# A change to a kernel

A Trainium2 kernel in raw Bass. Each change is traced through the code before it is run; then its result is given, and at the end why.

## The inputs

From the reference program:

~~~python
kernel_name = 'mk_adaln_d2_jaxref_r4_6d61d8'
~~~

The reference program's inputs, by name, type and shape:

~~~text
L0_attn_query: float32 [4, 2048, 256]
L0_attn_Wq: float32 [256, 256]
L0_attn_bq: float32 [256]
L0_attn_Wk: float32 [256, 256]
L0_attn_bk: float32 [256]
L0_attn_Wv: float32 [256, 256]
L0_attn_bv: float32 [256]
L0_attn_Wo: float32 [256, 256]
L0_attn_bo: float32 [256]
L0_attn_proj: float32 [16, 64, 16]
L0_ffn_Wr: float32 [48, 256]
L0_ffn_W1: float32 [48, 4, 256, 256]
L0_ffn_b1: float32 [48, 4, 256]
L0_ffn_W2: float32 [48, 4, 256, 64]
L0_ffn_b2: float32 [48, 4, 64]
L0_c: float32 [4, 256]
L0_wmod: float32 [256, 1536]
L1_attn_A_log: float32 [16, 256]
L1_attn_B: float32 [16, 256]
L1_attn_C: float32 [256, 16]
L1_attn_D: float32 [256]
L1_ffn_W_r: float32 [256, 256]
L1_ffn_W_k: float32 [256, 256]
L1_ffn_W_v: float32 [256, 256]
L1_ffn_mu_r: float32 [256]
L1_ffn_mu_k: float32 [256]
L1_c: float32 [4, 256]
L1_wmod: float32 [256, 1536]
~~~

## The kernel

This version passes the check below. Parts that the changes do not touch are left out, as marked.

~~~python
from contextlib import ExitStack
from itertools import chain, islice
import concourse.bass as bass
from concourse import mybir
F32 = mybir.dt.float32
BF16 = mybir.dt.bfloat16
I32 = mybir.dt.int32
U16 = mybir.dt.uint16
ALU = mybir.AluOpType
ACT = mybir.ActivationFunctionType
AX_X = mybir.AxisListType.X
P = 128
B, N, D = 4, 2048, 256
# ... lines 14 to 19 left out
BG = TB // G
H, J = 16, 64
DH = D // H
NPAIR = H // 2
VW = DH + 1
EX, S4, M, K4 = 48, 4, 256, 64
CAP = int(1.5 * T / EX)
CT = CAP // P
# ... lines 28 to 33 left out
ROW = D + EX
# ... lines 35 to 45 left out
        self.sem, self.n = sem, 0
# ... lines 47 to 54 left out
    def sem(self, name, stack=None):
        return (stack or self.stack).enter_context(self.nc.semaphore(name))
# ... lines 57 to 60 left out
def view(ap, *dims, at=0):
    return bass.AP(ap.tensor, ap.offset + at, [list(ap.ap[0]), *[list(d) for d in dims]])
# ... lines 63 to 79 left out
    c.ident = c.sbuf("ident", [P, P])
# ... lines 81 to 116 left out
    order = []
    def steps(name, i, n, ends_open=False):
        for part in range(n):
# ... lines 120 to 165 left out
def attention(c, a, x, hrow, logits_dram, logit_tops, mod_drams, mods_stored, acc):
    nc = c.nc
    pe, act, dve, pool, sp = nc.tensor, nc.scalar, nc.vector, nc.gpsimd, nc.sync
    ps = c.ps
# ... lines 170 to 173 left out
    with ExitStack() as st:
        used = []
        def sem(name):
            used.append(c.sem(name, st))
            return used[-1]
# ... lines 179 to 259 left out
        rows = [((0, P), (P, P))] * 4 + [((0, EX),)]
# ... lines 261 to 272 left out
        def load_proj(engine, heads):
            engine.wait_ge(blocks_cleared, 1)
            for h in heads:
                at = h % (H // KH) * DH
                engine.dma_start(blocks[h % 2 * J:h % 2 * J + J, h // 2, at:at + DH], a["L0_attn_proj"][h]).then_inc(ld_proj, 16)
# ... lines 278 to 322 left out
        def turn_weight(n):
            pe.wait_ge(ld_weight[n], 16 * len(rows[n]))
# ... lines 325 to 339 left out
        def pe_setup():
# ... lines 341 to 352 left out
            for i, section in enumerate((SA, CA)):
                for k in range(KH):
                    at = (i * KH + k) * B
# ... lines 356 to 427 left out
        order = attention_order()
        first_use, emptied = {}, []
        for name, part, i in order:
# ... lines 431 to 449 left out
        def work_emptied(step, n=0):
            at = first_use[step] + n - 2
# ... lines 452 to 454 left out
        def pool_program():
# ... lines 456 to 464 left out
            for name, part, i in order:
# ... lines 466 to 496 left out
                elif name == "router" and 2 <= part <= 5:
# ... lines 498 to 510 left out
                    if part == (2 if i < NG - 1 else 5):
                        pool.tensor_tensor(xr[:, i % 2], xr[:, i % 2], view(igb_row[:, b % 2, :], [0, G], [1, D]), ALU.mult).then_inc(x1_scaled, 1)
# ... lines 513 to 543 left out
        def pe_program():
            pe_setup()
            for step in order:
# ... lines 547 to 560 left out
                if name == "key":
                    s = i % 2
                    if part == 0:
                        pe.wait_ge(normed, i + 1)
                        for k in range(KH):
                            bank = ps[work(step, k)]
# ... lines 567 to 570 left out
                    elif part in (1, 2, 3):
                        if part == 1:
                            pe.wait_ge(hT_ready, 2 * i + 2)
                        for n, (w, half) in enumerate({1: ((wk, 0), (wk, 1)), 2: ((wq, 0),), 3: ((wq, 1),)}[part]):
                            bank = ps[work(step, n)]
# ... lines 576 to 579 left out
                    elif part in (4, 5):
                        bank = ps[work(step)]
                        pe.wait_ge(*work_emptied(step))
                        for t in range(2):
                            at = (2 * (part - 4) + t) * P
# ... lines 585 to 588 left out
                    else:
                        bank = ps[work(step)]
                        pe.wait_ge(squares, 2 * i + part - 5)
                        pe.wait_ge(*work_emptied(step))
                        for t in range(G):
                            for k in range(KH):
                                at = t * H + k * (H // KH)
# ... lines 596 to 609 left out
                elif name == "key_sums":
                    if part == 1:
# ... lines 612 to 614 left out
                        pe.transpose(ps[SUM][0:H, 0:P], stabs[:, 0, :], c.ident[:, :]).then_inc(sums_pe, 1)
# ... lines 616 to 621 left out
                    elif part == 3:
                        pe.wait_ge(sums_dve, 8 * i + 6)
                        pe.wait_ge(sums_act, 5 * i + 2)
                        for t in range(TB):
                            pe.wait_ge(factored, TB * i + t + 1)
                            pe.wait_ge(ek_ready, TB * i + t + 1)
                            for pair in range(NPAIR):
                                at = 64 * (pair % 2)
# ... lines 630 to 636 left out
                        for pair in range(NPAIR):
                            at = 64 * (pair % 2)
# ... lines 639 to 654 left out
                elif name == "query_turn":
                    if part == 0:
                        pe.wait_ge(eq_ready, i + 1)
                    bank = ps[work(step)]
# ... lines 659 to 687 left out
                elif (name, part) == ("router", 6):
                    pe.wait_ge(h2_mod, i + 1)
                    for k in range(KH):
                        bank = ps[work(step, k)]
# ... lines 692 to 695 left out
                elif (name, part) == ("router", 7):
                    pe.wait_ge(h2T_ready, 2 * i + 2)
                    bank = ps[work(step)]
# ... lines 699 to 702 left out
        def act_program():
            act_setup()
            for step in order:
# ... lines 706 to 709 left out
                if name == "key":
# ... lines 711 to 724 left out
                    elif part in (2, 3):
                        m_, at = part - 2, i % BG * 512
# ... lines 727 to 731 left out
                    elif part in (6, 7):
                        at = i % BG * G
# ... lines 734 to 736 left out
                        act.activation(diag[:, 7 - part, at:at + G, :].rearrange("p t h -> p (t h)"),
                                       ps[work(step)][:, 0:G * H], ACT.Copy).then_inc(diag_ready, 1)
# ... lines 739 to 752 left out
                elif (name, part) == ("key_sums", 3):
                    act.wait_ge(sums_pe, 6 * i + 4)
                    act.activation(kvT[0:2 * VW, :], ps[SUM][0:2 * VW, :], ACT.Copy).then_inc(sums_act, 1)
# ... lines 756 to 761 left out
                elif name == "query_turn":
# ... lines 763 to 765 left out
                    act.activation(eT[:, s, 4 * part:4 * part + 4, :].rearrange("p a n -> p (a n)"), ps[work(step)][:, :],
                                   ACT.Copy).then_inc(eT_ready, 1)
                elif (name, part) == ("query_finish", 0):
# ... lines 769 to 771 left out
                    act.activation(oT[:, s].rearrange("p k n -> p (k n)"), ps[FIN][:, 0:D], ACT.Copy).then_inc(oT_ready, 1)
                elif (name, part) == ("router", 6):
                    if i:
                        act.wait_ge(logits_mm, i)
                    for k in range(KH):
                        act.wait_ge(h2_turned, 2 * i + k + 1)
                        act.activation(h2T[:, k, :], ps[work(step, k)][:, :], ACT.Copy).then_inc(h2T_ready, 1)
                elif (name, part) == ("router", 7):
# ... lines 780 to 783 left out
                    act.activation(lg[:, :], ps[work(step)][0:EX, :], ACT.Copy).then_inc(lg_ready, 1)
        def dve_program():
# ... lines 786 to 811 left out
            for step in order:
# ... lines 813 to 829 left out
                elif name == "key" and part in (4, 5):
# ... lines 831 to 836 left out
                    dve.tensor_tensor(v[:, vt:vt + 2, :, 0:DH], ps[work(step)][:, :].rearrange("p (t h d) -> p t h d", t=2, h=H),
                                      view(bv_row[:, :], [0, 2], [DH, H], [1, DH]), ALU.add).then_inc(v_ready, 1)
# ... lines 839 to 852 left out
                elif name == "key_sums":
# ... lines 854 to 856 left out
                    elif part == 1:
# ... lines 858 to 862 left out
                        dve.tensor_scalar(stabs[0:H, 2, :], c.ident[0:H, 0:H], stabs[0:H, 1, 0:1], None, ALU.mult).then_inc(sums_dve, 1)
# ... lines 864 to 900 left out
                elif (name, part) == ("query_out", 0):
# ... lines 902 to 905 left out
                    dve.scalar_tensor_tensor(out=u[:, s], in0=ps[SUM][:, 0:H * VW].rearrange("p (h d) -> p h d", d=VW), scalar=RATIO,
                                             in1=view(f_q[:, i % TB, :], [1, H], [0, VW]), op0=ALU.mult, op1=ALU.mult).then_inc(u_ready, 1)
# ... lines 908 to 942 left out
CONV_CH = 8
CONV_Q = D // 4 // CONV_CH
# ... lines 945 to 948 left out
def experts(c, a, logits_dram, logit_tops, hrow, acc, idx_dram, conv, kernel_dram):
    nc = c.nc
    pe, act, dve, pool, sp = nc.tensor, nc.scalar, nc.vector, nc.gpsimd, nc.sync
    W1, b1, W2, b2 = (a[f"L0_ffn_{n}"] for n in ("W1", "b1", "W2", "b2"))
    ps = c.ps
    SK = S4 * KH
    PW = RADIX * EG
    NW, NX = 3, 6
    MC = D // 4
    CH = CONV_CH
    I16 = mybir.dt.int16
    TURN, SEL, HID, LIST, OUT, BACK = 0, 1, (2, 3, 4), 5, 6, 7
    with ExitStack() as st:
        used = []
        def sem(name):
            used.append(c.sem(name, st))
            return used[-1]
# ... lines 966 to 980 left out
        b2T = sb("b2_columns", [P, KH, EX])
        w1 = sb("w1", [P, NW, SK, M])
        w2 = sb("w2", [P, NW, SK, K4])
        xg = sb("gathered", [P, NX, CT, ROW])
        late = sb("late", [P, 2 * SK * CAP + 3 * CT * D + 4 * KH * CAP])
        hT = late[:, 0:2 * SK * CAP].rearrange("p (s i n) -> p s i n", s=2, i=SK)
        at_y = 2 * SK * CAP
        y = late[:, at_y:at_y + 3 * CT * D].rearrange("p (s t d) -> p s t d", s=3, t=CT)
        at_yT = at_y + 3 * CT * D
        yT = late[:, at_yT:at_yT + 2 * KH * CAP].rearrange("p (s k n) -> p s k n", s=2, k=KH)
        at_xgT = at_yT + 2 * KH * CAP
        xgT = late[:, at_xgT:at_xgT + 2 * KH * CAP].rearrange("p (s k n) -> p s k n", s=2, k=KH)
        w_tok = xg[:, :, :, :].rearrange("p a b r -> p (a b r)")[:, 0:NT * EX].rearrange("p (n e) -> p n e", e=EX)
        b1n = hot_lo[:, 0].rearrange("p a w n -> p (a w n)").bitcast(F32)[:, 0:3 * P].rearrange("p (i m) -> p i m", i=3)
        b2n = hot_lo[0:EX, 1].rearrange("p a w n -> p (a w n)").bitcast(F32)[:, 0:D]
# ... lines 996 to 1004 left out
        top_diag = sb("top_diagonal", [EX, EX])
        nrep = sb("minus_tops", [P, EX])
        rz = sb("inverse_sums", [P, EX])
# ... lines 1008 to 1023 left out
        a4, b4, c4 = sb("a_log_by_state", [P, MC]), sb("b_by_state", [P, MC]), sb("c_by_state", [P, MC])
        minus_b4 = sb("minus_b_by_state", [P, MC])
        steps = sb("steps", [P, P + 1])
        back = sb("steps_back", [P, 1])
        odd = sb("odd", [P, 1], I32)
        back_sign = sb("back_sign", [P, 1])
        zeros = sb("tap_zeros", [P, 2, P])
        into, outof, tile_power, quarter, d4 = (conv[n] for n in ("into", "outof", "tile_power", "quarter", "d_by_quarter"))
# ... lines 1032 to 1037 stand in the diff
        hot_ready, compacted, masked_ready, index_ready = (sem(n) for n in ("hot_ready", "compacted", "masked_ready", "index_ready"))
        xg_turned, xgT_ready, hidden_mm, h_ready, out_mm = (sem(n) for n in ("xg_turned", "xgT_ready", "hidden_mm", "h_ready", "expert_mm"))
        yT_ready, y_turned, y_ready = sem("yT_ready"), sem("y_turned"), sem("y_ready")
        tops_ready, tops_spread, row_tops, exp_ready, exp_turned, exp_stored = (
# ... lines 1042 to 1045 left out
        conv_made, conv_signs, into_exp, exponents, powers, signed_powers = (
            sem(n) for n in ("conv_made", "conv_signs", "into_exp", "exponents", "powers", "signed_powers"))
# ... lines 1048 to 1057 left out
        def chs_of(q):
            return slice(q * CH, q * CH + CH)
        def conv_part(e):
            part = e - CONV_FROM
            if 0 <= part < 4:
                return "into", part
# ... lines 1064 to 1069 stand in the diff
            step = c.pool_step
            top = 4.0 ** (LEVELS - 1)
            for two in range(2):
                for key in range(2):
# ... lines 1074 to 1106 left out
            pool.memset(quarter[:, :], 1.0)
# ... lines 1108 to 1112 left out
            pool.affine_select(out=quarter[:, :], in_=quarter[:, :], compare_op=ALU.is_ge, fill=0.0,
                               base=0, pattern=[[-32, 4]], channel_multiplier=1).then_inc(step.sem, 1)
            pool.wait_ge(step.sem, step.up())
            pool.affine_select(out=quarter[:, :], in_=quarter[:, :], compare_op=ALU.is_ge, fill=0.0,
                               base=31, pattern=[[32, 4]], channel_multiplier=-1).then_inc(conv_made, 1)
# ... lines 1118 to 1122 left out
            def conv_steps(e):
                kind, q = conv_part(e - 1)
                if kind == "into":
                    if q == 0:
                        pool.wait_ge(ld_conv, 16 * 14)
# ... lines 1128 to 1130 left out
                        pool.tensor_scalar(minus_b4[:, :], b4[:, :], -1.0, None, ALU.mult).then_inc(step.sem, 1)
# ... lines 1132 to 1135 left out
                elif kind == "octet":
                    chs = chs_of(q)
                    pw = outof[:, chs, :]
                    pool.wait_ge(powers, q + 1)
# ... lines 1140 to 1146 stand in the diff
                    pool.tensor_tensor(outof[:, chs, :], view(a4[:, chs], [1, CH], [0, P + 1]),
                                       view(steps[:, :], [0, CH], [1, P + 1]), ALU.mult).then_inc(exponents, 1)
            def fetch(e):
                pool.wait_ge(ld_idx, 16 * (e // EG + 1))
                if e >= NX:
                    pool.wait_ge(y_ready, e - NX + 1)
                for k in range(CT):
                    pool.indirect_dma_start(
                        out=xg[:, e % NX, k, :], out_offset=None, in_=hrow,
                        in_offset=bass.IndirectOffsetOnAxis(idx[:, e // EG % 2, e % EG, k:k + 1], 0)).then_inc(gathered[e % NX], 16)
            def scatter(e):
                pool.wait_ge(y_ready, e + 1)
# ... lines 1159 to 1167 left out
            for e in range(EX + 2):
                if e + 3 < EX:
# ... lines 1170 to 1173 left out
        def sp_program():
            for g in range(NGROUP):
                sp.dma_start(expert_logits[:, g, :], logits_dram[g * EG:(g + 1) * EG, :].rearrange("e (k n) -> (e k) n", n=CHUNK)).then_inc(ld_logits[g], 16)
            sp.wait_ge(conv_made, 1)
            with nc.allow_non_contiguous_dma(reason="four thousand words"):
                for g in range(4):
                    sp.dma_start(a4[32 * g:32 * g + NS, :], a["L1_attn_A_log"][:, g * MC:(g + 1) * MC]).then_inc(ld_conv, 16)
                    sp.dma_start(b4[32 * g:32 * g + NS, :], a["L1_attn_B"][:, g * MC:(g + 1) * MC]).then_inc(ld_conv, 16)
                    sp.dma_start(c4[32 * g:32 * g + NS, :], a["L1_attn_C"][g * MC:(g + 1) * MC, :].rearrange("m s -> s m")).then_inc(ld_conv, 16)
            sp.dma_start(d4[:, :], a["L1_attn_D"].rearrange("(g m) -> g m", g=4)).then_inc(ld_conv, 16)
            sp.dma_start(into[:, :, :], everyone(a["L1_attn_A_log"])).then_inc(ld_conv, 16)
            sp.dma_start(b1n, b1.rearrange("e s (k m) -> (e s k) m", m=P).rearrange("(i p) m -> p i m", p=P)).then_inc(ld_b1, 16)
            sp.dma_start(b2n, b2.rearrange("e s k -> e (s k)")).then_inc(ld_b2, 16)
            sp.dma_start(kernel_dram.rearrange("(k p) n -> p k n", p=P)[:, :, P:2 * P], zeros[:, :, :]).then_inc(st_zeros, 16)
            def weights(e):
                s = e % NW
                sp.dma_start(w1[:, s], W1[e].rearrange("s (k p) m -> p (s k) m", p=P)).then_inc(ld_w1[s], 16)
                sp.dma_start(w2[:, s], W2[e].rearrange("s (k p) m -> p (s k) m", p=P)).then_inc(ld_w2[s], 16)
            for e in range(NW):
                weights(e)
            sp.wait_ge(exp_stored, NGROUP)
            sp.dma_start(hrow.rearrange("(n p) d -> p n d", p=P)[:, :, D:ROW], w_tok).then_inc(st_weights, 16)
# ... lines 1196 to 1201 stand in the diff
        def pe_program():
            def sum_counts(g, n):
                pe.wait_ge(counted_d, cut(g, n) + 1)
# ... lines 1205 to 1211 left out
            def turn_slots(g):
# ... lines 1213 to 1215 left out
                for j in range(4):
                    m = pe.transpose(ps[LIST][:, j * P:j * P + P], slot[:, j * P:j * P + P], c.ident[:, :])
# ... lines 1218 to 1221 left out
            def turn_exp(g):
# ... lines 1223 to 1225 left out
                for j in range(4):
                    m = pe.transpose(ps[HID[g % 3]][:, j * P:j * P + P], ew[:, g, j * P:j * P + P], c.ident[:, :])
# ... lines 1228 to 1234 left out
            def turn(e):
# ... lines 1236 to 1240 left out
                for k in range(KH):
                    for t in range(CT):
                        m = pe.transpose(ps[TURN][:, k * CAP + t * P:k * CAP + t * P + P], xg[:, e % NX, t, k * P:k * P + P], c.ident[:, :])
                m.then_inc(xg_turned, 1)
            def hidden(e, j):
                n = 4 * e + j // 2
                if j == 0:
                    pe.wait_ge(xgT_ready, e + 1)
                    pe.wait_ge(ld_w1[e % NW], 16 * (e // NW + 1))
                if j % 2 == 0 and n >= 3:
                    pe.wait_ge(h_ready, n - 2)
                for k in range(KH):
                    m = pe.matmul(ps[HID[n % 3]][:, j % 2 * CAP:(j % 2 + 1) * CAP], w1[:, e % NW, j // 2 * KH + k, j % 2 * P:j % 2 * P + P],
# ... lines 1254 to 1256 left out
            def output(e):
                pe.wait_ge(h_ready, 4 * e + 4)
                pe.wait_ge(ld_w2[e % NW], 16 * (e // NW + 1))
                if e:
                    pe.wait_ge(yT_ready, e)
                for pair in range(S4 // 2):
                    for k in range(KH):
                        for s in range(2):
                            i = (2 * pair + s) * KH + k
                            m = pe.matmul(ps[OUT][s * K4:(s + 1) * K4, pair * CAP:(pair + 1) * CAP], w2[:, e % NW, i, :], hT[:, e % 2, i, :],
                                          start=(k == 0), stop=(k == KH - 1), skip_group_check=True)
                m.then_inc(out_mm, 1)
            def turn_back(e):
                pe.wait_ge(yT_ready, e + 1)
                if e:
                    pe.wait_ge(y_ready, e)
                for t in range(CT):
# ... lines 1274 to 1279 stand in the diff
                    return
                if n < CUTS:
                    sum_counts(g, n)
# ... lines 1283 to 1288 left out
            for n in range(CUTS):
                sum_counts(0, n)
                if n == 0:
                    pe.wait_ge(tops_ready, 1)
                    pe.matmul(ps[LIST][:, 0:EX], c.ones[0:EX, :], top_diag[:, :], start=True, stop=True).then_inc(tops_spread, 1)
                sum_counts(1, n)
                if n == 2:
                    pe.wait_ge(row_tops, 1)
                    pe.wait_ge(ld_b1, 16)
                    for i in range(3):
                        pe.transpose(ps[LIST][:, i * P:i * P + P], b1n[:, i, :], c.ident[:, :])
                    pe.wait_ge(ld_b2, 16)
                    for k in range(KH):
                        m = pe.transpose(ps[LIST][:, 3 * P + k * EX:3 * P + (k + 1) * EX], b2n[:, k * P:(k + 1) * P], c.ident[0:EX, 0:EX])
# ... lines 1303 to 1314 left out
            for e in range(EX + 2):
                if e + 1 < EX:
                    turn(e + 1)
                if e < EX:
                    for j in range(SK):
                        hidden(e, j)
                        if e == 0 and j == 1:
                            turn_slots(1)
                        if e == 0 and j == 5:
                            sum_exp(1)
                        if j in (2, 6):
# ... lines 1326 to 1335 stand in the diff
                    compact(e // EG + 1, 2 * (e % EG))
        def act_program():
            def conv_steps(e):
                kind, q = conv_part(e)
                if kind == "into":
                    if q == 0:
                        act.wait_ge(ld_conv, 16 * 14)
                        act.wait_ge(conv_made, 1)
                    piece = into[:, 4 * q:4 * q + 4, :]
                    act.activation(piece, piece, ACT.Exp, scale=back[:, 0:1]).then_inc(into_exp, 1)
                elif kind == "octet":
                    chs = chs_of(q)
                    act.wait_ge(exponents, q + 1)
                    act.activation(outof[:, chs, :], outof[:, chs, :], ACT.Exp).then_inc(powers, 1)
# ... lines 1350 to 1359 left out
            def by_token(g):
                act.wait_ge(exp_turned, g + 1)
                out = view(w_tok, [EX, 4], [1, EG], [4 * EX, CHUNKS], at=g * EG)
                act.activation(out, ps[HID[g % 3]][:, :].rearrange("p (j e k) -> p j e k", j=4, e=EG), ACT.Copy).then_inc(exp_stored, 1)
# ... lines 1364 to 1372 left out
            def turned(e):
# ... lines 1374 to 1376 left out
                act.activation(xgT[:, e % 2].rearrange("p k n -> p (k n)"), ps[TURN][:, 0:2 * CAP], ACT.Copy).then_inc(xgT_ready, 1)
# ... lines 1378 to 1389 left out
            for e in range(EX):
                if e + 1 < EX:
# ... lines 1392 to 1394 left out
                for n in range(SK // 2):
# ... lines 1396 to 1398 left out
                    for i in (2 * n, 2 * n + 1):
                        m = act.activation(hT[:, e % 2, i, :], ps[HID[(4 * e + n) % 3]][:, i % 2 * CAP:(i % 2 + 1) * CAP], ACT.Gelu,
                                           bias=b1T[:, e * SK + i:e * SK + i + 1], scale=1.0)
                    m.then_inc(h_ready, 1)
                search_step(e, 3 * (e % EG) + 2)
# ... lines 1404 to 1409 stand in the diff
                m.then_inc(step.sem, 1)
                dve.wait_ge(step.sem, step.up())
            def keys(g):
# ... lines 1413 to 1462 left out
            def slots(g):
# ... lines 1464 to 1467 left out
                dve.tensor_tensor_scan(rank[:, :], other[:, :], view(c.zero[:, :], [0, CHUNK]), cl(OFF), ALU.add, ALU.add)
# ... lines 1469 to 1476 left out
            def digits(g):
# ... lines 1478 to 1480 left out
                out = view(slot_i[:, :, :], [EG, 4], [1, EG], [4 * EG, CHUNKS])
# ... lines 1482 to 1500 left out
            def onehots(g, piece, part):
# ... lines 1502 to 1514 left out
                elif part == 1:
                    dve.tensor_tensor(low.rearrange("p n (r e) -> p n r e", e=EG),
                                      view(lo[:, tiles, :], [EG, HOT], [0, RADIX], [1, EG]), numbers, ALU.is_equal).then_inc(step.sem, 1)
# ... lines 1518 to 1522 left out
                else:
                    dve.wait_ge(step.sem, step.n)
                    dve.tensor_tensor(low.rearrange("p n (r e) -> p n r e", e=EG), low.rearrange("p n (r e) -> p n r e", e=EG),
                                      view(tile_no[:, tiles, :], [EG, HOT], [0, RADIX], [1, EG]), ALU.mult).then_inc(hot_ready, 1)
            def spread(g):
# ... lines 1528 to 1530 left out
                dve.tensor_tensor(masked[:, :, :], ps[LIST][:, 0:2 * PW].rearrange("p (r e) -> p r e", e=EG),
                                  view(own[:, :], [0, 2 * RADIX], [1, EG]), ALU.mult).then_inc(masked_ready, 1)
# ... lines 1533 to 1543 left out
            def weigh(e):
# ... lines 1545 to 1550 left out
                m.then_inc(y_ready, 1)
            def signs():
                dve.wait_ge(conv_made, 1)
# ... lines 1554 to 1578 left out
            for g in range(2):
                keys(g)
                count(g, 0)
                if g == 0:
                    chain(dve.tensor_reduce(col[0:EX, TOP:TOP + 1], logit_tops[:, :], AX_X, ALU.max))
                    dve.tensor_scalar(top_diag[:, :], c.ident[0:EX, 0:EX], col[0:EX, TOP:TOP + 1], -1.0, ALU.mult, ALU.mult).then_inc(tops_ready, 1)
            for n in range(1, CUTS + 1):
                for g in range(2):
# ... lines 1587 to 1596 left out
                    if n == 4 and g == 0:
                        dve.wait_ge(b1_turned, 1)
                        dve.tensor_copy(b2T[:, :, :].rearrange("p k e -> p (k e)"), ps[LIST][:, 3 * P:3 * P + KH * EX])
# ... lines 1600 to 1613 left out
            for e in range(EX + 2):
# ... lines 1615 to 1634 left out
                if 1 <= e <= EX:
# ... lines 1636 to 1647 left out
def mixer(c, x_all, acc, kernel_dram, conv, mod_dram):
    nc = c.nc
    pe, act, dve, pool, sp = nc.tensor, nc.scalar, nc.vector, nc.gpsimd, nc.sync
    ps = c.ps
    MC = D // 4
    acc_t = acc.rearrange("(n p) d -> p n d", p=P)
    mod0, mod1 = mod_dram
    with ExitStack() as st:
        used = []
        def sem(name):
            used.append(c.sem(name, st))
            return used[-1]
# ... lines 1660 to 1663 left out
        NA = 4
        CH = 8
        NR = 4
        NQ = MC // CH
        ld_gate, ld_scale, ld_acc, ld_taps = sems("ld_mix_gate", B), sems("ld_mix_scale", B), sems("ld_mix_acc", NG), sems("ld_taps", NR)
# ... lines 1669 to 1675 stand in the diff
        with ExitStack() as tmp:
            def tb(name, shape, dtype=F32):
                return c.sbuf(name, shape, dtype, stack=tmp)
            gb_row, ca_row, sa_row = (tb(f"mix_{n}", [P, B, D]) for n in ("gb", "ca", "sa"))
            at = tb("mix_normal", [P, NA, G, D])
            U = 2 * G
# ... lines 1682 to 1690 stand in the diff
                for g in range(NG):
                    b = g // BG
                    if g % BG == 0:
                        sp.dma_start(gb_row[:, b, :], everyone(mod0[b, GB, :])).then_inc(ld_gate[b], 16)
                    sp.dma_start(x_all[:, g * G:g * G + G, :], acc_t[:, g * G:g * G + G, :]).then_inc(ld_acc[g], 16)
                    if g % BG == 0:
# ... lines 1697 to 1718 stand in the diff
                for u in range(-1, NU + 1):
                    for g in (2 * u + 2, 2 * u + 3):
                        if g < NG:
# ... lines 1722 to 1724 left out
                            pool.tensor_tensor(tiles, tiles, view(gb_row[:, g // BG, :], [0, G], [1, D]), ALU.mult).then_inc(gated, 1)
# ... lines 1726 to 1730 left out
                    if u >= 1:
                        pool.wait_ge(normal, 2 * u)
                        pool.wait_ge(ld_scale[(2 * u - 1) // BG], 32)
                        xn = at[:, (2 * u - 1) % NA]
                        pool.tensor_tensor(xn, xn, view(ca_row[:, (2 * u - 1) // BG, :], [0, G], [1, D]), ALU.mult).then_inc(half_scaled, 1)
                pool.wait_ge(h3_done, 1)
            def act_norm():
                for g in range(NG):
                    u, at0 = g // 2, g % 2 * G
                    if g % BG == 0:
                        b = g // BG
                        act.wait_ge(ld_scale[b], 32)
                        act.activation(ps[ROWS + b][:, 0:D], ca_row[:, b, :], ACT.Copy)
                        act.activation(ps[ROWS + b][:, D:2 * D], sa_row[:, b, :], ACT.Copy).then_inc(rows_kept, 1)
# ... lines 1745 to 1747 left out
                    for t in range(G):
                        m = act.activation(at[:, g % NA, t, :], x_all[:, g * G + t, :], ACT.Identity, bias=rs[:, u % 2, 2, at0 + t:at0 + t + 1],
# ... lines 1750 to 1752 left out
            def dve_norm():
                step = c.dve_step
                def chain(m):
# ... lines 1756 to 1763 stand in the diff
                    if u < NU:
                        for t in range(U):
                            if t % G == 0:
# ... lines 1767 to 1776 left out
                    if u:
                        g = 2 * u - 2
                        xn = at[:, g % NA]
                        dve.wait_ge(rows_kept, g // BG + 1)
                        dve.wait_ge(normal, g + 1)
                        chain(dve.tensor_tensor(xn, xn, bank_row(g // BG, 0), ALU.mult))
                        shift(g)
                        dve.wait_ge(half_scaled, u)
# ... lines 1785 to 1792 stand in the diff
        taps = sb("toeplitz_reversed", [P, NR, CH, P])
        backward = sb("conv_out", [P, 2, CH // 2, P])
        state = sb("states", [P, 2, CH * NT + 1])
        def channel(n):
            q, g = divmod(n, 4)
            return g * MC + q * CH
        def out_bank(n):
            return 2 + n % 3
# ... lines 1801 to 1807 stand in the diff
                src = bass.AP(kernel_dram.tensor, channel(n) * 2 * P, [[1, P], [2 * P, CH], [1, P]])
                sp.dma_start(taps[:, n % NR], src).then_inc(ld_taps[n % NR], 16)
        def pe_program():
            pe.wait_ge(h3_done, 1)
            pe.wait_ge(cleared, 1)
            def states(q):
                if q >= 2:
                    pe.wait_ge(scanned, q - 1)
                for g in range(4):
                    for i in range(CH):
                        ch = g * MC + q * CH + i
                        m = pe.matmul(ps[q % 2][32 * g:32 * g + NS, i * NT:(i + 1) * NT], conv["into"][:, :, ch], h3[:, ch, :],
                                      start=True, stop=True, skip_group_check=True)
                m.then_inc(states_mm, 1)
            def convolve(n):
                q, g = divmod(n, 4)
                bank, ch = ps[out_bank(n)], channel(n)
# ... lines 1825 to 1827 left out
                for i in range(CH):
                    half, cols = slice(i % 2 * NT, i % 2 * NT + NT), slice(i // 2 * P, i // 2 * P + P)
                    pe.matmul(bank[half, cols], h3[:, ch + i, :], taps[:, n % NR, i, :], start=(i < 2), stop=False, skip_group_check=True)
                pe.wait_ge(state_ready, q + 1)
                for i in range(CH):
                    half, cols = slice(i % 2 * NT, i % 2 * NT + NT), slice(i // 2 * P, i // 2 * P + P)
                    m = pe.matmul(bank[half, cols], state[32 * g:32 * g + NS, q % 2, i * NT:(i + 1) * NT],
                                  conv["outof"][32 * g:32 * g + NS, q * CH + i, 0:P], start=False, stop=True, skip_group_check=True)
                m.then_inc(conv_mm, 1)
            def turned(n):
                bank = ps[turn_bank(n)]
# ... lines 1839 to 1841 left out
                for i in range(CH // 2):
                    m = pe.transpose(bank[:, i * P:i * P + P], backward[:, n % 2, i, :], c.ident[:, :])
                m.then_inc(conv_turned, 1)
            states(0)
            for n in range(4 * NQ + 1):
                if n % 4 == 0 and n // 4 + 1 < NQ:
                    states(n // 4 + 1)
                if n < 4 * NQ:
# ... lines 1850 to 1852 left out
        def act_program():
            for n in range(4 * NQ):
# ... lines 1855 to 1857 left out
                act.activation(backward[:, n % 2], view(ps[out_bank(n)][:, :], [P, CH // 2], [-1, P], at=P - 1), ACT.Copy).then_inc(conv_out, 1)
        def dve_program():
            step = c.dve_step
            dve.wait_ge(h3_done, 1)
            for bank in (0, 1):
                m = dve.memset(ps[bank][:, :], 0.0)
            m.then_inc(cleared, 1)
            def scan(q):
# ... lines 1866 to 1868 left out
                dve.tensor_copy(decay[:, s], view(conv["tile_power"][:, q * CH:q * CH + CH], [1, CH], [0, NT])).then_inc(step.sem, 1)
# ... lines 1870 to 1873 left out
                dve.tensor_tensor_scan(state[:, s, 1:CH * NT + 1], decay[:, s].rearrange("p m n -> p (m n)"), ps[q % 2][:, :], 0.0,
                                       ALU.mult, ALU.add).then_inc(scanned, 1)
                dve.wait_ge(scanned, q + 1)
                dve.memset(state[:, s, 0:CH * NT:TB], 0.0).then_inc(state_ready, 1)
            scan(0)
            for n in range(4 * NQ + 1):
                if n % 4 == 0 and n // 4 + 1 < NQ:
                    scan(n // 4 + 1)
                if n:
                    dve.wait_ge(conv_turned, n)
                    part = view(x_all[:, :, :], [1, CH], [D, NT], at=channel(n - 1))
                    dve.tensor_tensor(part, part, ps[turn_bank(n - 1)][:, :].rearrange("p (m n) -> p m n", m=CH), ALU.add).then_inc(conv_added, 1)
# ... lines 1886 to 1890 left out
def channel_mix(c, a, x_all, out, mod1):
    nc = c.nc
    pe, act, dve, pool, sp = nc.tensor, nc.scalar, nc.vector, nc.gpsimd, nc.sync
    ps = c.ps
    out_t = out.rearrange("b (n p) d -> p (b n) d", p=P)
    with ExitStack() as st:
        def sem(name):
            return c.sem(name, st)
# ... lines 1899 to 1921 left out
        r_mm, r_ready, v_mm, y_ready, y_summed = (sem(n) for n in ("cm_r_mm", "cm_r", "cm_v_mm", "cm_y", "cm_y_summed"))
# ... lines 1923 to 1937 left out
        def pe_program():
# ... lines 1939 to 1944 left out
            for name, g in order():
# ... lines 1946 to 1964 left out
                elif name == "receptance":
                    for pair in range(G // 2):
                        if g:
                            pe.wait_ge(r_ready, 2 * (g - 1) + pair + 1)
                        for t in range(2):
                            at = (2 * pair + t) * P
# ... lines 1971 to 1973 left out
                elif name == "values":
                    pe.wait_ge(gate_kept, b + 1)
                    pe.wait_ge(kact_ready, 2 * g + 2)
                    for pair in range(G // 2):
                        if g:
                            pe.wait_ge(y_ready, 2 * (g - 1) + pair + 1)
                        for t in range(2):
                            at = (2 * pair + t) * P
# ... lines 1982 to 1984 left out
        def act_program():
# ... lines 1986 to 1988 left out
            for n, dst in enumerate((wr, wk, wv)):
                act.wait_ge(weight_turned, n + 1)
                act.activation(dst[:, :, :].rearrange("p k d -> p (k d)"), ps[2 + n][:, :], ACT.Copy).then_inc(weight_copied, 1)
            act.wait_ge(ld_columns, 16 * 4)
            for name, g in order():
                s, b = g % 2, g * G // TB
                if name == "turned":
                    if g >= 2:
                        act.wait_ge(mixed_ready, g - 1)
                    if g * G % TB == 0:
                        act.activation(hT[:, s, :, 0:1], view(c.zero[:, :], [1, KH], [1, 1]), ACT.Copy).then_inc(hT_edge, 1)
                    else:
                        act.wait_ge(hT_ready, 2 * g)
                        act.activation(hT[:, s, :, 0:1], hT[:, 1 - s, :, 512:513], ACT.Copy).then_inc(hT_edge, 1)
# ... lines 2003 to 2012 left out
                elif name == "receptance":
                    if g >= 2:
                        act.wait_ge(y_ready, 2 * (g - 1))
# ... lines 2016 to 2029 left out
        def pool_program():
            step = c.pool_step
            for name, g in order():
# ... lines 2033 to 2051 left out
                elif name == "values":
                    pool.wait_ge(y_ready, 2 * g + 2)
                    pool.tensor_tensor(y[:, s], y[:, s], x_all[:, g * G:g * G + G, :], ALU.add).then_inc(y_summed, 1)
        def dve_program():
            step = c.dve_step
            for name, g in order():
# ... lines 2058 to 2084 left out
                elif name == "values":
# ... lines 2086 to 2088 left out
                    for pair in range(G // 2):
                        dve.wait_ge(v_mm, 2 * g + pair + 1)
                        dve.tensor_tensor(y[:, s, 2 * pair:2 * pair + 2, :], r[:, s, 2 * pair:2 * pair + 2, :],
                                          ps[6 + pair][:, :].rearrange("p (t d) -> p t d", t=2), ALU.mult).then_inc(y_ready, 1)
# ... lines 2093 to 2100 left out
def build(nc, a, out):
    with ExitStack() as stack:
        c = Core(nc, stack)
        c.ps = [stack.enter_context(nc.psum_tensor(f"ps{i}", [P, 512], F32)) for i in range(8)]
        hrow = nc.dram_tensor("hrow", (T, ROW), F32).ap()
        logits_dram = nc.dram_tensor("logits_dram", (EX, T), F32).ap()
        mod_dram = [nc.dram_tensor(f"mod{i}_dram", (B, 7, D), F32).ap() for i in range(2)]
        acc = nc.dram_tensor("acc", (T, D), F32).ap()
# ... lines 2109 to 2114 stand in the diff
        attention(c, a, a["L0_attn_query"], hrow, logits_dram, logit_tops, mod_dram, mods_stored, acc)
        keep = stack.enter_context(ExitStack())
        conv = {name: c.sbuf(name, shape, stack=keep) for name, shape in (
            ("into", [P, NS, D]), ("outof", [P, D // 4, P + 1]), ("tile_power", [P, D // 4]),
            ("quarter", [P, 4]), ("d_by_quarter", [4, D // 4]))}
        experts(c, a, logits_dram, logit_tops, hrow, acc, idx_dram, conv, kernel_dram)
        lists.close()
        x_all = stack.enter_context(nc.sbuf_tensor("x_all", [P, NT, D], F32, side="right"))
        mixer(c, x_all, acc, kernel_dram, conv, mod_dram)
# ... lines 2124 to 2146 left out
~~~

## The check

Each version is built for the chip and then run in the instruction-level simulator with its race detector on. The run must end, and the outputs must be finite and agree with the reference within bounds. A version can fail by a data race, a semaphore race, a deadlock, NaN or inf, wrong values, a read of memory that it has not written, or a refusal by the build. The simulator fills memory that was never written with NaN and refuses most reads of bytes that still belong to an earlier tile.

## Change 1, to the kernel above

~~~diff
--- before.py
+++ after.py
@@ -1032,6 +1032,7 @@
         ld_w1, ld_w2, gathered, scattered = sems("ld_w1_", NW), sems("ld_w2_", NW), sems("gathered", NX), sems("scattered", 2)
         ld_b2, ld_b1, ld_idx, st_idx, ld_conv, ld_logits = (
             sem("ld_b2"), sem("ld_b1"), sem("ld_idx"), sem("st_idx"), sem("ld_conv"), sems("ld_logits", NGROUP))
+        taps_summed, taps_copied = sem("taps_summed"), sem("taps_copied")
         st_zeros, st_weights = sem("st_tap_zeros"), sem("st_weights")
         tables_made = sem("tables_made")
         pool_made, b1_turned, b1_ready = sem("expert_masks"), sem("b1_turned"), sem("b1_ready")
@@ -1064,6 +1065,12 @@
             if 4 <= part < 4 + CONV_Q:
                 return "octet", part - 4
             return None, None
+        def new_taps(channels):
+            inside = channels.start < NW * SK * M // P
+            rows, at = (w1[0:4], channels.start) if inside else (late[0:4], channels.start - NW * SK * M // P)
+            return view(rows, [P, channels.stop - channels.start], [1, P], at=at * P)
+        TAP_STEPS = MC // 4
+        IN_W1 = NW * SK * M // P
         def search(e):
             return e // EG + 2 if e < EG * (NGROUP - 2) else None
         def pool_program():
@@ -1140,7 +1147,7 @@
                     pool.tensor_scalar(tile_power[:, chs], pw[:, :, 0], 1.0, None, ALU.mult).then_inc(step.sem, 1)
                     pool.wait_ge(step.sem, step.up())
                     pool.tensor_tensor(pw[:, :, 0::2], pw[:, :, 0::2], view(b4[:, chs], [1, CH], [0, P // 2 + 1]), ALU.mult)
-                    pool.tensor_tensor(pw[:, :, 1::2], pw[:, :, 1::2], view(minus_b4[:, chs], [1, CH], [0, P // 2]), ALU.mult)
+                    pool.tensor_tensor(pw[:, :, 1::2], pw[:, :, 1::2], view(minus_b4[:, chs], [1, CH], [0, P // 2]), ALU.mult).then_inc(signed_powers, 1)
                 kind, q = conv_part(e)
                 if kind == "octet":
                     chs = chs_of(q)
@@ -1196,6 +1203,10 @@
             for e in range(NW, EX):
                 sp.wait_ge(out_mm, e - NW + 1)
                 weights(e)
+            taps_dram = kernel_dram.rearrange("(g m) n -> g m n", g=4)
+            for part in (slice(0, IN_W1), slice(IN_W1, MC)):
+                sp.wait_ge(taps_copied, part.stop // 4)
+                sp.dma_start(taps_dram[:, part, 0:P], new_taps(part)).then_inc(c.taps_stored, 16)
             sp.wait_ge(st_zeros, 16)
             for e in (EX - 2, EX - 1):
                 sp.wait_ge(scattered[e % 2], scatters(e))
@@ -1274,6 +1285,18 @@
                     for k in range(KH):
                         m = pe.transpose(ps[BACK][:, t * D + k * P:t * D + k * P + P], yT[:, e % 2, k, t * P:t * P + P], c.ident[:, :])
                 m.then_inc(y_turned, 1)
+            def taps_step(n):
+                bank = ps[HID[n % 3]]
+                if n >= 3:
+                    pe.wait_ge(taps_copied, n - 2)
+                elif n == 0:
+                    pe.wait_ge(h_ready, 4 * EX)
+                    pe.wait_ge(signed_powers, CONV_Q)
+                    pe.wait_ge(ld_conv, 16 * 14)
+                    pe.wait_ge(conv_made, 1)
+                pe.matmul(bank[0:4, :], quarter[:, :], outof[:, 4 * n:4 * n + 4, 1:P + 1], start=True, stop=False, skip_group_check=True)
+                pe.matmul(bank[0:4, P - 1::P], c.ident[0:4, 0:4], d4[:, 4 * n:4 * n + 4], start=False, stop=True,
+                          skip_group_check=True).then_inc(taps_summed, 1)
             def search_step(e, n):
                 g = search(e)
                 if g is None or e >= EX:
@@ -1326,10 +1349,23 @@
                             search_step(e, 3 * (e % EG) + j // 4)
                         if j == 4 and e // EG + 1 < NGROUP and 1 <= e % EG <= 4:
                             compact(e // EG + 1, 2 * (e % EG) - 1)
-                if e >= 2:
+                        if e == EX - 1 and j == 1:
+                            turn_back(e - 2)
+                        if e == EX - 1 and j == 4:
+                            output(e - 1)
+                if e == EX - 1:
+                    turn_back(e - 1)
+                    continue
+                if e >= 2 and e != EX:
                     turn_back(e - 2)
                 if 1 <= e <= EX:
                     output(e - 1)
+                if e == EX:
+                    for n in range(3):
+                        taps_step(n)
+                elif e == EX + 1:
+                    for n in range(3, TAP_STEPS):
+                        taps_step(n)
                 if e < EX:
                     search_step(e, 3 * (e % EG) + 2)
                 if e // EG + 1 < NGROUP and e % EG < 4:
@@ -1404,6 +1440,10 @@
                 if e % EG == 4 and e // EG + 1 < NGROUP:
                     send_index(e // EG + 1)
                 conv_steps(e)
+            for n in range(TAP_STEPS):
+                act.wait_ge(taps_summed, n + 1)
+                act.activation(new_taps(slice(4 * n, 4 * n + 4)), ps[HID[n % 3]][0:4, :].rearrange("g (m l) -> g m l", m=4),
+                               ACT.Copy).then_inc(taps_copied, 1)
         def dve_program():
             step = c.dve_step
             def chain(m):
@@ -1669,7 +1709,6 @@
         gated, aggr, rows_kept, shifts, normal, half_scaled, h3_part = (
             sem(n) for n in ("gated", "mix_aggr", "mix_rows_kept", "mix_shifts", "mix_normal", "half_scaled", "h3_part"))
         h3_done, cleared = sem("h3_done"), sem("banks_cleared")
-        taps_summed, taps_copied, st_taps = sem("taps_summed"), sem("taps_copied"), sem("st_taps")
         states_mm, scanned, state_ready, conv_mm, conv_out, conv_turned, conv_added = (
             sem(n) for n in ("states_mm", "scanned", "state_ready", "conv_mm", "conv_out", "conv_turned", "conv_added"))
         h3 = sb("h3_by_channel", [P, D, NT])
@@ -1682,9 +1721,7 @@
             NU = NT // U
             st_, mv, rs = tb("mix_stats", [P, U, 6]), tb("mix_mean_var", [P, 2, U, 2]), tb("mix_rstd", [P, 2, 3, U])
             minus_half = tb("mix_minus_half", [P, U])
-            new_taps = view(h3[0:4, :, :], [P, MC], [1, P])
             ROWS = 2
-            TAPS = (6, 7)
             def bank_row(b, kind):
                 return view(ps[ROWS + b][:, kind * D:kind * D + D], [0, G], [1, D])
             def sp_norm():
@@ -1697,22 +1734,6 @@
                         sp.dma_start(ca_row[:, b, :], everyone(mod1[b, CA, :])).then_inc(ld_scale[b], 16)
                         sp.dma_start(sa_row[:, b, :], everyone(mod1[b, SA, :])).then_inc(ld_scale[b], 16)
                 sp.wait_ge(h3_done, 1)
-            def pe_taps():
-                for n in range(2 * NQ):
-                    bank = ps[TAPS[n % 2]]
-                    if n >= 2:
-                        pe.wait_ge(taps_copied, n - 1)
-                    pe.matmul(bank[0:4, :], conv["quarter"][:, :], conv["outof"][:, 4 * n:4 * n + 4, 1:P + 1], start=True, stop=False,
-                              skip_group_check=True)
-                    pe.matmul(bank[0:4, P - 1::P], c.ident[0:4, 0:4], conv["d_by_quarter"][:, 4 * n:4 * n + 4], start=False, stop=True,
-                              skip_group_check=True).then_inc(taps_summed, 1)
-            def act_taps():
-                for n in range(2 * NQ):
-                    act.wait_ge(taps_summed, n + 1)
-                    act.activation(new_taps[:, 4 * n:4 * n + 4, :], ps[TAPS[n % 2]][0:4, :].rearrange("g (m l) -> g m l", m=4),
-                                   ACT.Copy).then_inc(taps_copied, 1)
-                act.wait_ge(taps_copied, 2 * NQ)
-                act.dma_start(kernel_dram.rearrange("(g m) n -> g m n", g=4)[:, :, 0:P], new_taps).then_inc(st_taps, 16)
             def pool_norm():
                 pool.memset(minus_half[:, :], -0.5).then_inc(c.pool_step.sem, 1)
                 pool.wait_ge(c.pool_step.sem, c.pool_step.up())
@@ -1756,8 +1777,6 @@
                     m.then_inc(step.sem, 1)
                     dve.wait_ge(step.sem, step.up())
                 def shift(g):
-                    if g == 0:
-                        dve.wait_ge(st_taps, 16)
                     m = dve.tensor_tensor(view(h3[:, :, :], [1, G], [NT, D], at=g * G), at[:, g % NA], bank_row(g // BG, 1), ALU.add)
                     m.then_inc(h3_part if g < NG - 1 else h3_done, 1)
                 for u in range(NU + 1):
@@ -1785,8 +1804,6 @@
                         shift(2 * u - 1)
             sp_norm()
             pool_norm()
-            pe_taps()
-            act_taps()
             act_norm()
             dve_norm()
         decay = sb("tile_decay", [P, 2, CH, NT])
@@ -1801,7 +1818,7 @@
         def turn_bank(n):
             return 5 + n % 3
         def sp_program():
-            sp.wait_ge(st_taps, 16)
+            sp.wait_ge(c.taps_stored, 32)
             for n in range(4 * NQ):
                 if n >= NR:
                     sp.wait_ge(conv_mm, n - NR + 1)
@@ -2109,6 +2126,7 @@
         idx_dram = nc.dram_tensor("idx_dram", (EX // EG, EG, CAP), I32).ap()
         kernel_dram = nc.dram_tensor("kernel_dram", (D, 2 * P), F32).ap()
         mods_stored = c.sems("mod_stored", 2)
+        c.taps_stored = c.sem("taps_stored")
         constants(c)
         lists = ExitStack()
         logit_tops = lists.enter_context(nc.sbuf_tensor("logit_tops", [EX, NG], F32, side="right"))
~~~

### Trace

1. Hunks in order.
   - experts gains `taps_summed` and `taps_copied`. It also gains `new_taps(channels)`, a view of partitions 0 to 3 of `w1` or `late`, with `TAP_STEPS = 16` and `IN_W1 = 48`.
   - Pool's last octet multiply now increments `signed_powers`.
   - SP stores the taps in two DMAs on the core-level `c.taps_stored`.
   - PE gains `taps_step(n)` on `HID` banks 2, 3, 4. `turn_back` and `output` move for the last experts.
   - ACT copies 16 tap banks after its expert loop.
   - mixer loses `st_taps`, `pe_taps`, `act_taps` and the DVE `st_taps` wait before `h3`. Its SP program now waits `c.taps_stored` for 32.
   - build creates `c.taps_stored`.

2. Sizes. `CAP = int(1.5*8192/48) = 256`, `SK = 8`, `MC = 64`, `CONV_Q = 8`. `w1` holds 3*8*256 = 6144 words per partition, which is 48 channels of 128. Channels 48 to 63 need 2048 words. `late` from word 0 is `hT` slot 0, exactly `SK*CAP = 2048` words. n = 11 covers 44 to 47 in `w1`; n = 12 starts at 48, so `inside` is false and `at` is 0. No step straddles the two buffers, and nothing goes out of bounds.

3. PE order at the end.
   - e = 46 is as before: `turn_back(44)`, `output(45)`.
   - e = 47: `turn_back(45)` after j = 1, `output(46)` after j = 4, `turn_back(46)` after the loop, then `continue`.
   - e = 48: `e != EX` bars `turn_back`; `output(47)` runs, then taps 0 to 2.
   - e = 49: `turn_back(47)`, then taps 3 to 15.

   Each expert is output and turned back once. The `continue` skips `search_step(47, ..)`, where `search` gives None, and `compact`, whose group would be `NGROUP`. Nothing is lost.

4. Can the earlier `turn_back` and `output` deadlock? `turn_back(45)` waits `yT_ready` 46, fed by `output(45)` one trip earlier, and `y_ready` 45, fed by `turn_back(44)`. `output(46)` waits `h_ready` 188, which expert 46 completes. `turn_back(46)` waits `yT_ready` 47, fed by `output(46)` just issued, and `y_ready` 46, fed by `turn_back(45)`. None depends on a later PE instruction. The DVE lines between are left out, but the printed producers all lie earlier on PE.

5. Does tap step 0 overtake anything? It waits `h_ready` 4*48 = 192, so ACT has read every `HID` bank. It waits `signed_powers` 8, one per octet. It also waits `ld_conv` for 224: 12 loads in the loop plus `d4` and `into` make 14. If Pool's last octet sat as late as its e = 48, `y_ready` 47 would already be obtainable through `turn_back(46)`. The even-column multiply has no increment. Each Q7 core takes its instructions in order on its own partitions, and completion of the odd-column multiply needs all eight cores, so it covers the even one too.

6. Bank reuse. Tap n = 3 uses bank 2 again and waits `taps_copied` 1; n = 8 waits 6; n = 15 waits 13. Each is the copy of n - 3. The first matmul opens all 512 columns of partitions 0 to 3. The second has `start=False` on columns 127, 255, 383 and 511, whose bits are set, so it adds. The operands are 128 x 4 with 128 x 512, and 4 x 4 with 4 x 4, all starting at partition 0. Legal.

7. Does ACT overwrite live weights or `hT`? `taps_summed` 1 follows every `hidden`, `output(46)` and `output(47)` on PE, and matmuls complete in program order. The last `w1` loads were waited for by PE in `hidden`. `hT` slot 0 was last read by `output(46)`. Closed by `act.wait_ge(taps_summed, n + 1)`.

8. SP store. For the first part `part.stop // 4` = 12, for the second 16, matching the copies. Columns 0 to 127 of `kernel_dram` are disjoint from the zeros in 128 to 255. SP sees 16, so ACT's writes are complete before the second DMA. The two DMAs share one semaphore, but the only wait is for the full 32. The mixer's toeplitz loads follow that wait, so the DRAM side is ordered.

9. What protects the source bytes of these two DMAs? They read `w1[0:4]` and `late[0:4]` in SBUF, which belong to the experts stage. After issuing, SP waits `st_zeros` and `scattered`, never `c.taps_stored`. That name is new with this change, so no unchanged line can name it. Its one wait is in the mixer's `sp_program`, issued after `sp_norm()`, whose last act is `sp.wait_ge(h3_done, 1)`. All of the norm phase therefore runs before this wait on the store's semaphore.

10. Does the norm phase write those bytes? On the left the mixer starts after `conv`: into 16384 B, outof 64*129*4 = 33024 B, plus small parts, near 49 KiB. `h3` is 64 KiB above that. The three row tiles are 12 KiB and `at` 16 KiB. `x_all` takes 64 KiB on the right. With about 208 KiB usable, the mixer covers nearly everything above `conv`, and `w1` (24 KiB) and `late` (30 KiB) lie above `conv` too. Tensors allocated before `w1` are partly left out, so exact addresses cannot be formed. The gaps appear too small for these two ranges.

11. Is another order available? The removed lines had `dve.wait_ge(st_taps, 16)` before DVE's first `h3` write. Now `shift(0)` waits for nothing of the kind, and neither do the SP loads of `gb_row` and `x_all` or ACT's writes of `at`. A stage-end barrier on SP would show the DMAs issued, not complete. The Trainium skill's DMA page says DMAs through one engine start in order but overlap, and gives the completion semaphore as the ordering a kernel author has. It also says a later descriptor's completion on the same queue of one SDMA engine implies that earlier reads finished. This lowers the danger for writes that wait on later SP loads, but it does not order the first SP load's own writes. The stage-end lines are left out, and a wait there that covers the store would save it.

12. Remaining places. mixer's banks 6 and 7 lose their taps use, and `turn_bank` begins after `h3_done`. `act_norm` writes banks 2 to 5; ACT itself read the tap banks last, and the left-out stage end likely orders its writes after those reads. The new local semaphores are all waited: `taps_copied` to 16 by SP, `taps_summed` to 16 by ACT. No semaphore race shows.

13. Weighing. The arithmetic, bank rotation and PE order hold. The one open fault is the tap store's SBUF read, unordered with the mixer's writes over the released `w1` and `late`. The forecast is a data race reported on those bytes. The doubt lies in unseen addresses and stage-end code, and in how the detector treats DMAs of one queue.

Verdict before the run: it fails with a data race (chance of passing: 38 in 100).

### Result

The version failed with a data race.

~~~text
RaceCondition: Single-core race (core 0)
WRITE(mix_gb) without proper synchronization with prior op READ(late) that updates taps_stored to 32, but this WRITE only waited on taps_stored >= 0. Both are SDMA packets (numbered per (queue, engine) ring, over the whole run, in the order their producers registered them): prior is packets on HWDGE queue of SP (qSPDynamicHW) engines 0,1,2,3 (#234 on engine 0); current is packets on HWDGE queue of SP (qSPDynamicHW) engines 0,1,2,3,4,5,6,7,8,9,10,11,12,13,14,15 (#235 on engine 0): the two DMAs spray these bytes over their engines differently (or the simulator does not know which engine moves wh [cut]
Prior Instruction I-11020 :  SP DMACopy wait:S[taps_copied]>=16 out=[dt.float32@kernel_dram_set+12288:[[16384, 4], [256, 16], [1, 128]]] in=[dt.float32@late_set:[[7680, 4], [128, 16], [1, 128]]] queue=qSPDynamicHW mode=Copy oob_is_err=True cce_op=AluOpType.bypass single_packet=False ant_dge_precooked=True  update:S[taps_stored]+=16
Current Instruction I-17188 :  SP DMACopy out=[dt.float32@mix_gb_set:[[1024, 128], [1, 256]]] in=[dt.float32@mod0_dram_set+1280:[[0, 128], [1, 256]]] queue=qSPDynamicHW mode=Copy oob_is_err=True cce_op=AluOpType.bypass single_packet=False ant_dge_precooked=True  update:S[ld_mix_gate0]+=16
~~~

## Trying a fix

Steps 9 to 11 found this fault. The prior READ(late) is I-11020, the second tap store; the write is I-17188, `mix_gb`, which had waited for `taps_stored` >= 0. `experts` must see 32 before its memory is released, since several mixer engines write there. The message is cut.

~~~diff
--- before.py
+++ after.py
@@ -1209,4 +1209,5 @@
                 sp.dma_start(taps_dram[:, part, 0:P], new_taps(part)).then_inc(c.taps_stored, 16)
             sp.wait_ge(st_zeros, 16)
+            sp.wait_ge(c.taps_stored, 32)
             for e in (EX - 2, EX - 1):
                 sp.wait_ge(scattered[e % 2], scatters(e))
~~~

The two stores add 16 each, so 32 means that both reads of `w1` and `late` are complete, and SP issues `mix_gb` only after that. Both stores are issued before the wait, and the copies do not depend on later SP lines, so no deadlock follows. The other mixer engines likely meet SP at the left-out stage end. If they do not, a race from another engine would show. A second hidden fault is the remaining risk, and it seems small. Chance of passing: 88 in 100.

The patched version passed the check.

The run confirms that a wait for 32 at the end of `experts` cures the fault; the patched version was not run on a chip. It gives up the overlap of the tap store with the mixer's norm phase, and makes the mixer's own wait for 32 redundant. "several mixer engines write there" is a guess at addresses: the message shows `mix_gb` alone. That other engines meet SP at the left-out stage end is likely, not shown.

## Why change 1 failed

The rule, from the message and the Trainium skill's DMA page: sharing a queue does not order DMAs across engines, and the ordering a kernel author has is the completion semaphore. Within one queue of one engine a later write does follow an earlier read, but the read runs on four engines and the write on all 16. Before the change the store's source was `h3`, and `dve.wait_ge(st_taps, 16)` held back DVE's first write over it. A chip can be harmed, depending on timing; not run.

The trace in hindsight. The forecast was right. Steps 9 to 11 decided it, and they hold. Recounted: `late` is 4096 + 1536 + 2048 = 7680 words, as in the message, and `IN_W1` is 48.

Step 10 rested on left-out addresses and step 11 on left-out stage-end lines. The result settles both for `late`: `mix_gb` overlaps it, and nothing that satisfies the detector stood between.

The other half of the finding, `w1`, was not reported. In the patched version both buffers remain sources, and the one wait covers both stores before SP leaves `experts`.

To carry over. When a DMA reads SBUF that its stage releases, check that each next-stage writer of the source bytes is ordered after that read. A wait on the DMA's completion semaphore does this. A load issued later from the same queue needs it too, unless the load writes those bytes on the same engines that read them.
